# A change to a kernel

A Trainium2 kernel in raw Bass. Each change is traced through the code before it is run; then its result is given, and at the end why.

## The inputs

From the reference program:

~~~python
kernel_name = 'mk_prb_d2_jaxref_r8_6b1a92'
~~~

The reference program's inputs, by name, type and shape:

~~~text
L0_attn_hidden_states: float32 [2, 1024, 256]
L0_attn_W_qkvz: float32 [256, 12288]
L0_attn_W_ba: float32 [256, 64]
L0_attn_conv_w: float32 [8192, 4]
L0_attn_dt_bias: float32 [32]
L0_attn_A_log: float32 [32]
L0_attn_norm_w: float32 [128]
L0_attn_W_out: float32 [4096, 256]
L0_ffn_W_r: float32 [8, 256]
L0_ffn_b_r: float32 [8]
L0_ffn_W1: float32 [1024, 256]
L0_ffn_b1: float32 [1024]
L0_ffn_W2: float32 [256, 1024]
L0_ffn_b2: float32 [256]
L0_ffn_A1: float32 [8, 8, 256]
L0_ffn_B1: float32 [8, 1024, 8]
L0_ffn_A2: float32 [8, 8, 1024]
L0_ffn_B2: float32 [8, 256, 8]
L1_attn_Wq: float32 [16, 256]
L1_attn_Wk: float32 [16, 256]
L1_attn_Wog: float32 [256, 256]
L1_attn_Wig: float32 [256, 256]
L1_attn_Wo: float32 [256, 256]
L1_attn_g_norm_w: float32 [256]
L1_ffn_w_gate: float32 [256, 1024]
L1_ffn_w_up: float32 [256, 1024]
L1_ffn_w_down: float32 [1024, 256]
~~~

## The kernel

This version passes the check below. Parts that the changes do not touch are left out, as marked.

~~~python
from contextlib import ExitStack, contextmanager
import concourse.bass as bass
from concourse import mybir
F32 = mybir.dt.float32
U32 = mybir.dt.uint32
ALU = mybir.AluOpType
ACT = mybir.ActivationFunctionType
AX = mybir.AxisListType
P = 128
B, T, D = 2, 1024, 256
KT = D // P
C = T // P
NT = B * C
HK, HV, DK = 16, 32, 128
U = 4
STEPS = HK * C
PAIRS = STEPS // 2
# ... lines 18 to 20 left out
H = P // 2
MAT = H * (H + 1)
LN_EPS = 1e-5
class Step:
    def __init__(self, i, off):
        self.i, self.off = i, off
        self.live = i is not None or 0 <= off < STEPS
# ... lines 28 to 30 left out
    def at(self, scale=1, add=0):
        return self.count(scale * self.off + add, scale * SLOTS)
    def done(self, back=0):
        return self.at(1, 1 - back)
    def part(self, j, back=0):
        return self.at(2, j + 1 - back)
    def pairs(self, scale=1, add=0):
        return self.count(scale * (self.off // 2) + add, scale * SLOTS // 2)
# ... lines 39 to 43 left out
    def back(self, lag):
        return Step(self.i, self.k - lag)
# ... lines 46 to 48 left out
def phase_semaphores(nc):
    held = []
    def new(name):
        held.append(nc.alloc_semaphore(name))
        return held[-1]
    yield new
    nc.clear_and_free_semaphores(held)
    nc.all_engine_barrier()
def masks(nc, ctx):
    sb = lambda n, s, d=F32: ctx.enter_context(nc.sbuf_tensor(n, s, d))
# ... lines 59 to 66 left out
    made = ctx.enter_context(nc.semaphore("masks_made"))
    rows_made = ctx.enter_context(nc.semaphore("rows_made"))
    m["made"] = made
    with nc.Block() as block:
        @block.gpsimd
        def _(pool):
            for k in ("ident", "le", "gt", "ones", "row0", "row1"):
                last = pool.memset(m[k][:], 1.0 if k in ("le", "gt", "ones") else 0.0)
            last.then_inc(made, 1)
            pool.wait_ge(made, 1)
            pool.memset(m["row0"][0:H, :], 1.0).then_inc(rows_made, 1)
            pool.wait_ge(rows_made, 1)
            pool.memset(m["row1"][H:P, :], 1.0).then_inc(rows_made, 1)
# ... lines 80 to 84 left out
            pool.affine_select(out=m["gt"][:], in_=m["gt"][:], compare_op=ALU.is_ge, fill=0.0,
                               base=-1, pattern=[[-1, P]], channel_multiplier=1).then_inc(made, 1)
            pool.wait_ge(made, 2)
    return m
def delta_rule(nc, ins, m, l2, hd, acc, xn, xnT, gates, rows):
    S_P, S_S, S_F, S_L, S_D, S_E = 0, 1, 2, 6, 7, 8
    RING = 8
    with ExitStack() as ctx:
        sb = lambda n, sh, d=F32: ctx.enter_context(nc.sbuf_tensor(n, sh, d))
        ev = ctx.enter_context(phase_semaphores(nc))
# ... lines 95 to 99 left out
        conv = [sb(f"conv{h}", [P, 2, 4, B, H]) for h in range(2)]
        ykq = [sb(f"ykq{r}", [P, 2, 4, B, H]) for r in range(4)]
        yv = sb("yv", [P, 2, 4, B, H])
# ... lines 103 to 106 left out
        le4 = sb("le4", [P, U, H])
        rowb = [sb(f"rowb{r}", [P, U, H]) for r in range(2)]
        ET = sb("ET", [P, U, H])
        ETm = sb("ETm", [P, U, H])
        ETn = sb("ETn", [P, U, H])
        lower = sb("lower", [64, 16, 16])
        N = [sb(f"N{r}", [P, U, H]) for r in range(RING)]
        attn = [sb(f"attn{r}", [P, U, H]) for r in range(RING)]
# ... lines 115 to 121 stand in the diff
        Wb = sb("Wb", [64, 16, 16])
# ... lines 123 to 130 stand in the diff
        oq = [sb(f"oq{r}", [P, U, P]) for r in range(2)]
        zz = [sb(f"zz{r}", [P, B, 256]) for r in range(2)]
        gat = sb("gat", [P, U, P])
        gatn = sb("gatn", [P, U, P])
# ... lines 135 to 144 stand in the diff
        pKU = [bank[6 + b][:, 0:256].rearrange("p (v n) -> p v n", v=2) for b in range(B)]
        pAU = bU[3]
        half = (slice(0, H), slice(H, P))
        nd = nc.dram_tensor("blk_n", (4 * U * MAT,), F32, kind="Internal").ap()
        td = nc.dram_tensor("blk_t", (4 * U * MAT,), F32, kind="Internal").ap()
        wd = nc.dram_tensor("blk_w", (4 * U * MAT,), F32, kind="Internal").ap()
        def part_of(d, h):
# ... lines 152 to 157 stand in the diff
            "setup", "wz_in", "wo_in", "nw_in", "tz_in", "n_out", "blk_in", "t_out", "t_in", "w_out",
            "w_in"))
        (pa_mm, pb_mm, z_mm, kq_tp, v_tp, gram_mm, ks_mm, qs_mm, u_mm, up_mm, au_mm, g_tp, out_mm) = (
# ... lines 161 to 167 stand in the diff
        (acc_rdy, R_rdy, zz_rdy, y_rdy, Us_rdy, N_rdy, S_rdy, o_rdy, gat_rdy, attn_rdy) = (ev(n) for n in (
            "acc_rdy", "R_rdy", "zz_rdy", "y_rdy", "Us_rdy", "N_rdy", "S_rdy", "o_rdy", "gat_rdy", "attn_rdy"))
        tap_a = {k: ev(f"tap{k}a_rdy") for k in (2, 1, 0)}
        tap_b = {k: ev(f"tap{k}b_rdy") for k in (2, 1, 0)}
        (gs_rdy, ET_rdy, halo_rdy, sse_rdy, nrm_rdy, nn_rdy, der_rdy, o1_rdy, o2_rdy, o3_rdy, sc_rdy) = (
            ev(n) for n in ("gs_rdy", "ET_rdy", "halo_rdy", "sse_rdy", "nrm_rdy", "nn_rdy", "der_rdy",
                            "o1_rdy", "o2_rdy", "o3_rdy", "sc_rdy"))
        lower_rdy, ETn_rdy, le4_rdy = ev("lower_rdy"), ev("ETn_rdy"), ev("le4_rdy")
        rowb_in, rel_rdy = [ev(f"rowb{r}_in") for r in range(2)], ev("rel_rdy")
        base_in, tmp_rdy, row_rdy, base_rdy = ev("base_in"), ev("tmp_rdy"), ev("row_rdy"), ev("base_rdy")
        ln_st, ln_mv, ln_ve, ln_rs, ln_xn, ln_tp, ln_out = (ev("ln1_" + n) for n in (
            "st", "mv", "ve", "rs", "xn", "tp", "out"))
        qk_mm, qk_out = ev("ln1_qk_mm"), ev("ln1_qk_out")
# ... lines 181 to 183 left out
        ROWS = 14
# ... lines 185 to 192 left out
        def ends(eng, s, sem, t, back=0):
            if s.i is None:
                wait(eng, sem, min(t.done(back), STEPS))
        def upto(s, val):
            return min(val, STEPS) if s.i is None else val
        def held(eng, val):
            if not isinstance(val, int):
                eng.to_reg(val)
            return val
        def wait(eng, sem, val):
            if not (isinstance(val, int) and val <= 0):
                eng.wait_ge(sem, val)
        def last_chunk(s, back):
            return s.off(back) - (STEPS - C) if s.i is None and s.off(back) >= STEPS - C else None
# ... lines 207 to 210 left out
        with nc.Block() as block:
            @block.sync
            def _(sp):
# ... lines 214 to 219 left out
                for h in range(2):
                    sp.dma_start(part_of(td, h), zeros).then_inc(tz_in, 16)
                    sp.dma_start(part_of(wd, h), zeros).then_inc(tz_in, 16)
                def key_weights(s):
# ... lines 224 to 227 left out
                    sp.wait_ge(m["made"], 2)
# ... lines 229 to 232 left out
                    sp.dma_start(ckq[:, 0:1, :], cw[:, bass.ds(t.head(1, HK), 1), :]).then_inc(wkq_in, 16)
                    sp.dma_start(ckq[:, 1:2, :], cw[:, h, :]).then_inc(wkq_in, 16)
                def gate_weights(s):
# ... lines 236 to 239 left out
                    sp.wait_ge(m["made"], 2)
                    wait(sp, z_mm, free)
                    sp.dma_start(wz[:], wq[:, :, bass.ds(t.head(), 1), 4 * P:6 * P]).then_inc(wz_in, 16)
                def out_weights(s):
# ... lines 244 to 247 left out
                    sp.wait_ge(m["made"], 2)
                    wait(sp, out_mm, free)
                    sp.dma_start(wout[:], wo[:, bass.ds(t.head(2), 2), :]).then_inc(wo_in, 16)
                def decays(s):
# ... lines 252 to 255 left out
                    sp.wait_ge(m["made"], 2)
                    sp.wait_ge(hd["rows_out"], 64)
                    wait(sp, exp_rdy, free)
                    for b in range(B):
                        sp.dma_start(rowb[t.c % 2][half[b]].rearrange("p (s v) n -> p s (v n)", s=2),
                                     rows[t.c, b, :, bass.ds(t.head(), 1), :].rearrange("s h n -> s (h n)").partition_broadcast(H)
                                     ).then_inc(rowb_in[t.c % 2], 16)
                def value_weights(s):
                    t = s.back(S_P - 1)
                    if not t.live or t.c != 1 or (t.i is None and t.off < C):
                        return
                    free = held(sp, t.at(1, -1))
                    sp.wait_ge(m["made"], 2)
                    wait(sp, y_rdy, free)
                    h = bass.ds(t.head(), 1)
                    sp.dma_start(wv[:], wq[:, :, h, 2 * P:4 * P]).then_inc(wv_in, 16)
                    sp.dma_start(cv[:], cw[:, bass.ds(t.head(2, 2 * HK), 2), :]).then_inc(wv_in, 16)
                def base_out(s):
# ... lines 274 to 281 stand in the diff
                    wait(sp, t_in, before)
                    sp.wait_ge(tz_in, 64)
# ... lines 284 to 290 stand in the diff
                    wait(sp, x16_mm, solved)
                    for b in range(B):
                        sp.dma_start(Tp[r][half[b]].rearrange("p c u n -> p (c u) n"),
                                     matrices(td, 0, 2 * U, b)).then_inc(t_in, 16)
                    sp.wait_ge(m["made"], 2)
# ... lines 296 to 303 stand in the diff
                        return
                    made, read = held(sp, t.done()), held(sp, t.pairs(16))
                    sp.wait_ge(m["made"], 2)
                    wait(sp, N_rdy, made)
                    wait(sp, blk_in, read)
                    for b in range(B):
                        sp.dma_start(matrices(nd, U * (t.c % 2), U, b), N[t.c % RING][half[b]]).then_inc(n_out, 16)
                def base_load(s):
# ... lines 312 to 314 left out
                    sent, free = held(sp, t.at(32, 32)), held(sp, t.pairs())
                    sp.wait_ge(m["made"], 2)
                    wait(sp, n_out, sent)
                    wait(sp, base_rdy, free)
                    sp.dma_start(Bk[:], blocks(nd)).then_inc(blk_in, 16)
                def body(s):
                    base_load(s)
                    decays(s)
                    key_weights(s)
                    value_weights(s)
                    gate_weights(s)
                    out_weights(s)
                    base_out(s)
# ... lines 328 to 334 stand in the diff
                pool.memset(mhalf[:], -0.5)
                pool.memset(mkX[:], -1.0)
                pool.wait_ge(m["made"], 2)
                for u in range(U):
                    last = pool.tensor_copy(le4[half[0], u, :], m["le"][half[0], half[0]])
                last.then_inc(le4_rdy, 1)
                pool.wait_ge(le4_rdy, 1)
                for u in range(U):
                    last = pool.tensor_copy(le4[half[1], u, :], m["le"][half[1], half[1]])
# ... lines 344 to 356 left out
                def step_gates(s):
# ... lines 358 to 360 left out
                    pool.wait_ge(m["made"], 2)
                    wait(pool, S_rdy, t.part(1, 16))
                    pool.tensor_copy(gs[t.c][:].rearrange("p k u -> p (k u)"),
                                     gflat[:, bass.ds(t.at(NKIND * U), NKIND * U)]).then_inc(gs_rdy, 1)
                def derive(s):
# ... lines 366 to 369 left out
                    made, free = held(pool, t.done()), held(pool, t.done(8))
                    pool.wait_ge(m["made"], 2)
                    pool.wait_ge(ssq_rdy, made)
                    wait(pool, gatn_rdy, free)
                    pool.tensor_scalar(y[:, SSE, :], y[:, SSQ, :], 4e-6, None, ALU.add).then_inc(sse_rdy, 1)
# ... lines 375 to 380 left out
                    pool.tensor_tensor(y[:, CC, :].rearrange("p (b v) -> p b v", b=B),
                                       gs[t.c][:, BETA, :].rearrange("p (b v) -> p b v", b=B),
                                       y[:, NN, 0:2].unsqueeze(2).broadcast_to([P, B, 2]), ALU.mult).then_inc(der_rdy, 1)
                def causal(s):
# ... lines 385 to 388 left out
                    wait(pool, attn_rdy, t.done(1))
# ... lines 390 to 399 left out
                def halo(s):
# ... lines 401 to 405 left out
                    pool.wait_ge(m["made"], 2)
# ... lines 407 to 410 left out
                    else:
                        pool.tensor_copy(h[:, :, 0, :, 0:3], h[:, :, 3, :, H:H + 3]).then_inc(halo_rdy, 1)
                def out_scale(s):
# ... lines 414 to 421 left out
                    pool.wait_ge(m["made"], 2)
                    pool.wait_ge(o1_rdy, t.done())
                    pool.tensor_scalar(y[:, O2, :], y[:, O1, :], 1.0 / DK, 16e-6 * DK, ALU.mult,
                                       ALU.add).then_inc(o2_rdy, 1)
# ... lines 426 to 429 left out
                def base_start(t):
                    read, sent, begun, ones = (held(pool, v) for v in (
                        t.pairs(16, 16), t.pairs(16), t.pairs(2, 1), t.pairs(2, 2)))
                    pool.wait_ge(m["made"], 2)
                    pool.wait_ge(blk_in, read)
                    wait(pool, t_out, sent)
                    wait(pool, w_out, sent)
                    pool.tensor_tensor(Tb[:], Bk[:].rearrange("p j i -> p i j"), lower[:], ALU.mult).then_inc(base_in, 1)
                    pool.wait_ge(m["made"], 2)
# ... lines 439 to 441 left out
                def base_row(t, j):
                    tmp = btmp[:, 0:(15 - j) * j].rearrange("p (i c) -> p i c", c=j)
                    if j > 1:
                        pool.wait_ge(row_rdy, t.pairs(ROWS, j - 1))
# ... lines 446 to 448 left out
                    pool.wait_ge(tmp_rdy, t.pairs(ROWS, j))
# ... lines 450 to 469 left out
                def base_last(s):
# ... lines 471 to 475 left out
                    pool.wait_ge(m["made"], 2)
                    pool.wait_ge(row_rdy, t.pairs(ROWS, ROWS))
                    pool.tensor_copy(Wb[:], Tb[:].rearrange("p i c -> p c i")).then_inc(base_rdy, 1)
                def norm_scale(s):
# ... lines 480 to 484 left out
                    pool.tensor_scalar(lrs[:, two], lmv[:, two, 1], LN_EPS, None, ALU.add).then_inc(ln_ve, 1)
# ... lines 486 to 501 left out
            def _(pe):
# ... lines 503 to 512 left out
                def queries(s, h):
# ... lines 514 to 517 left out
                    for b in range(B):
                        i = pe.matmul(bank[7][half[b], 256:512], kq_of(t)[:, 1, quarter(t, h), b, :],
                                      S[:, 2 * b:2 * b + 2, :].rearrange("p v n -> p (v n)"), start=True, stop=True)
                    i.then_inc(qs_mm, 1)
                def x16(s):
                    t = s.back(S_L)
                    if not t.live:
                        return
                    T, Nt = Tp[t.c // 2 % 2][:, t.c % 2], N[t.c % RING]
                    loaded, before = held(pe, t.pairs(32, 32)), held(pe, t.done(1))
# ... lines 528 to 549 stand in the diff
                    if not t.live:
# ... lines 551 to 560 stand in the diff
                    if not t.live:
                        return
# ... lines 563 to 571 stand in the diff
                    if not t.live:
                        return
                    y = kq_of(t)
                    wait(pe, y_rdy, t.pairs(2, 1))
                    wait(pe, kd_rdy, t.done(1))
                    wait(pe, attn_rdy, t.done(1))
                    wait(pe, gT_rdy, t.done(S_E + 1 - S_F))
                    for j in range(2):
                        for h in range(2):
                            i = pe.transpose(bU[2][:, 2 * j + h], y[:, j, quarter(t, h)].rearrange("p b n -> p (b n)"), m["ident"][:])
                    i.then_inc(kq_tp, 1)
                def causal(s):
# ... lines 584 to 587 left out
                    wait(pe, attn_rdy, t.done(1))
# ... lines 589 to 595 left out
                def values(s):
# ... lines 597 to 599 left out
                    wait(pe, y_rdy, t.pairs(2, 2))
# ... lines 601 to 606 left out
                def project(s, j):
# ... lines 608 to 615 left out
                    if j:
                        wait(pe, acc_rdy, t.done(S_E + 1))
                        ends(pe, s, vb_rdy, t, S_F + 1)
                        ends(pe, s, braw_rdy, t, 1)
                    else:
                        wait(pe, zz_rdy, upto(s, t.done(S_L + 1)))
# ... lines 622 to 628 left out
                def zproj(s, h):
# ... lines 630 to 632 left out
                    if h == 0:
                        pe.wait_ge(wz_in, t.head(16, 16))
                        wait(pe, araw_rdy, upto(s, t.done(-S_L)))
# ... lines 636 to 642 left out
                def solve(s, h):
# ... lines 644 to 646 left out
                    ready, solved = held(pe, t.part(h)), held(pe, t.done())
                    pe.wait_ge(m["made"], 2)
                    wait(pe, R_rdy, ready)
                    wait(pe, w3_rdy, solved)
# ... lines 651 to 665 left out
                def attend(s, h):
# ... lines 667 to 669 left out
                    solved, made, read = held(pe, t.part(h)), held(pe, t.done()), held(pe, t.done(1))
                    pe.wait_ge(m["made"], 2)
                    wait(pe, Us_rdy, solved)
                    wait(pe, attn_rdy, made)
# ... lines 674 to 679 left out
                def gated_tp(s):
# ... lines 681 to 684 left out
                    wait(pe, kd_rdy, upto(s, t.done(S_F - S_E)))
                    wait(pe, attn_rdy, upto(s, t.done(S_F - S_E)))
# ... lines 687 to 692 left out
                def project_out(s):
# ... lines 694 to 698 left out
                    wait(pe, vb_rdy, upto(s, t.done(S_F - S_E)))
# ... lines 700 to 704 left out
                def norm_tp(s):
                    c = last_chunk(s, S_E + 3)
                    if c is None or c >= C:
                        return
                    pe.wait_ge(ln_xn, c + 1)
                    pe.wait_ge(kd_rdy, STEPS)
                    pe.wait_ge(gT_rdy, min(STEPS - C + c + 4, STEPS))
                    if c:
                        pe.wait_ge(ln_out, c)
                    for k in range(KT):
                        for h in range(2):
                            i = pe.transpose(bU[2][:, 2 * k + h], xn[:, 2 * c + h, k * P:(k + 1) * P], m["ident"][:])
                    i.then_inc(ln_tp, 1)
                def low_rank(s):
                    c = last_chunk(s, S_E + 4)
# ... lines 720 to 726 stand in the diff
                        n = 2 * c + h
                        for k in range(KT):
                            i = pe.matmul(bank[5][:, 32 * h:32 * h + 32], xnT[:, k, n * P:(n + 1) * P], l2["wqkT"][:, k, :],
                                          start=(k == 0), stop=(k == KT - 1))
                    i.then_inc(qk_mm, 1)
                def body(s):
                    keys(s, 0)
# ... lines 734 to 759 left out
            def _(act):
                act.wait_ge(setup, 4)
                act.wait_ge(nw_in, 16)
                def silu(s):
# ... lines 764 to 768 left out
                    if t.c % 2:
                        wait(act, v_tp, t.at(1, -1))
                    else:
                        wait(act, qs_mm, t.at(2, -12))
# ... lines 773 to 776 left out
                def ztanh(s):
# ... lines 778 to 782 left out
                    act.activation(zz[t.c % 2][:], bB[1], ACT.Tanh, scale=0.5).then_inc(zt_rdy, 1)
# ... lines 784 to 801 left out
                def clamp(s):
# ... lines 803 to 805 left out
                    act.wait_ge(rowb_in[t.c % 2], t.pairs(32, 32))
# ... lines 807 to 882 left out
                def low_rank_ev(s):
# ... lines 884 to 887 left out
                    act.activation(l2["qk"][:, 2 * c:2 * c + 2, :].rearrange("p n d -> p (n d)"), bank[5][:, 0:64],
                                   ACT.Copy).then_inc(qk_out, 1)
# ... lines 890 to 908 left out
            def _(dve):
# ... lines 910 to 914 left out
                def accumulate(s):
# ... lines 916 to 920 left out
                    dve.tensor_tensor(a, a, bank[0][:], ALU.add).then_inc(acc_rdy, 1)
                def norm_stats(s):
# ... lines 923 to 925 left out
                    dve.wait_ge(acc_rdy, STEPS - C + c + 1)
# ... lines 927 to 942 left out
                def rhs(s, h):
# ... lines 944 to 949 left out
                    for v in range(2):
                        u = 2 * h + v
                        i = dve.scalar_tensor_tensor(out=R[:, u, :], in0=pKS[:, v], scalar=gs[t.c][:, NGAM, u:u + 1],
                                                     in1=vb[t.c % RING][:, u, :], op0=ALU.mult, op1=ALU.add)
                    i.then_inc(R_rdy, 1)
                def gate(s):
# ... lines 956 to 958 left out
                    dve.wait_ge(zt_rdy, t.done())
                    z = zz[t.c % 2]
                    dve.scalar_tensor_tensor(out=z[:], in0=z[:], scalar=1.0, in1=bB[1], op0=ALU.add,
                                             op1=ALU.mult).then_inc(zz_rdy, 1)
                def xev16(s):
                    t = s.back(S_L)
                    if not t.live:
# ... lines 966 to 992 stand in the diff
                        return
                    y = (yv if t.c % 2 else kq_of(t))[:].rearrange("p j c b n -> p (j c b n)")
                    dve.wait_ge(tanh_rdy, t.done())
                    dve.scalar_tensor_tensor(out=y, in0=y, scalar=1.0,
                                             in1=conv[t.c % 2][:].rearrange("p j c b n -> p (j c b n)"), op0=ALU.add,
                                             op1=ALU.mult).then_inc(y_rdy, 1)
                def uscale(s, h):
# ... lines 1000 to 1005 left out
                    dve.tensor_tensor(Us[:, two], pU, ty[t.c][:, CC, two].unsqueeze(2).broadcast_to([P, 2, P]),
                                      ALU.mult).then_inc(Us_rdy, 1)
                def strict(s):
# ... lines 1009 to 1013 left out
                    wait(dve, x16_mm, t.done(RING))
                    wait(dve, n_out, t.at(32, 32 - 32 * RING))
                    split = lambda a: a.rearrange("p (s v) n -> p s v n", s=2)
                    dve.tensor_tensor(split(N[t.c % RING][:]), split(ETn[:]),
                                      pGram[:, :, 0, :].unsqueeze(2).broadcast_to([P, 2, 2, H]), ALU.mult).then_inc(N_rdy, 1)
                def attention(s):
# ... lines 1020 to 1026 left out
                    dve.tensor_tensor(split(attn[t.c % RING][:]), split(ETm[:]),
                                      pGram[:, :, 1, :].unsqueeze(2).broadcast_to([P, 2, 2, H]), ALU.mult).then_inc(attn_rdy, 1)
# ... lines 1029 to 1039 left out
                def output(s):
# ... lines 1041 to 1046 left out
                    dve.tensor_tensor(gat[:], oq[t.c % 2][:], pAU, ALU.add).then_inc(o_rdy, 1)
# ... lines 1048 to 1051 left out
                def tap(s, j, ks):
# ... lines 1053 to 1058 left out
                    for k in ks:
                        if k < 2:
                            dve.wait_ge(done[k + 1], t.done())
                        y = conv[h][:, j].rearrange("p c b n -> p (c b) n")
                        dve.scalar_tensor_tensor(out=y, in0=raw[h][:, j, :, :, k:k + H].rearrange("p c b n -> p (c b) n"),
                                                 scalar=cw[:, j, k:k + 1], in1=y, op0=ALU.mult,
                                                 op1=ALU.add).then_inc(done[k], 1)
                def body(s):
                    rhs(s, 0)
# ... lines 1068 to 1073 stand in the diff
                    update(s, 0)
                    silu(s)
                    tap(s, 0, (2,))
                    rhs(s, 1)
                    strict(s)
                    add_w2(s)
                    uscale(s, 1)
# ... lines 1081 to 1089 left out
ER, FT = E8 * RK, FFN // P
GA = ER + E8
def routed_tiles(nc, ctx):
    sb = lambda n, sh, d=F32: ctx.enter_context(nc.sbuf_tensor(n, sh, d))
# ... lines 1094 to 1100 left out
def front(nc, ins, m, l2, r, hd, x, xn, xnT):
# ... lines 1102 to 1104 left out
    with ExitStack() as ctx:
        tmp = lambda n, sh, d=F32: ctx.enter_context(nc.sbuf_tensor(n, sh, d))
        sem = ctx.enter_context(phase_semaphores(nc))
# ... lines 1108 to 1127 left out
        half = tmp("ln_half", [P, NT])
# ... lines 1129 to 1149 left out
        with nc.Block() as block:
# ... lines 1151 to 1183 left out
            def _(pool):
                sb_, leb, gtb, midb = sameb, l2["leb"], l2["gtb"], l2["midb"]
                pool.iota(ii[:], pattern=[[1, E8]], base=0, channel_multiplier=0)
                pool.memset(half[:], -0.5).then_inc(pool_rdy, 1)
# ... lines 1188 to 1202 left out
                pool.tensor_scalar(rstd[:], mv[:, :, 1], LN_EPS, None, ALU.add).then_inc(ve_rdy, 1)
                pool.wait_ge(ve_rdy, 1)
                pool.tensor_tensor(rstd[:], rstd[:], half[:], ALU.pow).then_inc(rstd_rdy, 1)
# ... lines 1206 to 1217 left out
            def _(pe):
                def bank(g):
# ... lines 1220 to 1304 left out
            def _(act):
                def bank(g):
# ... lines 1307 to 1348 left out
            def _(v):
                over = lambda t: t.unsqueeze(2).broadcast_to([P, NT, E8])
                rows = lambda t: t[:].unsqueeze(1).broadcast_to([P, NT, E8])
# ... lines 1352 to 1376 left out
                v.tensor_reduce(mx[:], pr[:], AX.X, ALU.add).then_inc(r_dve, 1)
# ... lines 1378 to 1408 left out
                v.tensor_tensor(rd[:], m["ident"][:].unsqueeze(1).broadcast_to([P, NT, P]),
                                rs[:].unsqueeze(2).broadcast_to([P, NT, P]), ALU.mult).then_inc(r_rd, 1)
# ... lines 1411 to 1416 left out
def routed_loop(nc, ins, m, l2, r, hd, x, xn, xnT, gates, rows):
    w1T, w2A, b1c, b2r, b1a, b1d, b2m, topw, wsum, sel, z1T, rb, wba, dtb, alog = (r[k] for k in (
        "w1T", "w2A", "b1c", "b2r", "b1a", "b1d", "b2m", "topw", "wsum", "sel", "z1T", "rb", "wba", "dtb", "alog"))
    with ExitStack() as ctx:
        sb = lambda n, sh, d=F32: ctx.enter_context(nc.sbuf_tensor(n, sh, d))
        sem = ctx.enter_context(phase_semaphores(nc))
# ... lines 1423 to 1451 left out
        with nc.Block() as block:
            @block.tensor
            def _(pe):
# ... lines 1455 to 1486 left out
                def down(n):
                    s, at = n // 4, n % 4 * P
# ... lines 1489 to 1575 left out
            def _(v):
                def start_sum(n):
                    if n >= 2:
                        v.wait_ge(x_rdy, n - 1)
                    v.scalar_tensor_tensor(out=yacc[n % 2][:], in0=b2r[:], scalar=wsum[:, n:n + 1], in1=x[:, n, :],
                                           op0=ALU.mult, op1=ALU.add).then_inc(y_rdy, 1)
                def sums(g):
# ... lines 1583 to 1586 left out
                    v.tensor_tensor(part, part, psB[:, g % 2, :], ALU.add).then_inc(s1_rdy, 1)
                def both(g):
# ... lines 1589 to 1594 left out
                    v.tensor_tensor(part, part, h0[s % 2][:, f, :], ALU.add).then_inc(hb_rdy, 1)
                def masked(n):
# ... lines 1597 to 1600 left out
                    v.tensor_tensor(z2[n % 2][:], psY[:, n % 2, D:D + 2 * ER].rearrange("p (k e r) -> p k e r", e=E8, r=RK),
                                    sel[:, n].unsqueeze(3).broadcast_to([P, 2, E8, RK]), ALU.mult).then_inc(z2_rdy, 1)
# ... lines 1603 to 1607 left out
                def weighted(n):
                    v.wait_ge(y_rdy, n + 1)
                    v.wait_ge(ub_mm, n + 1)
                    v.scalar_tensor_tensor(out=yacc[n % 2][:], in0=psY[:, n % 2, 0:D], scalar=topw[:, n:n + 1],
                                           in1=yacc[n % 2][:], op0=ALU.mult, op1=ALU.add).then_inc(yw_rdy, 1)
                def end_sum(n):
                    v.wait_ge(yw_rdy, n + 1)
                    v.wait_ge(y_mm, n + 1)
                    v.tensor_tensor(x[:, n, :], yacc[n % 2][:], psZ[:, P:P + D], ALU.add).then_inc(x_rdy, 1)
                def gate_sum():
# ... lines 1618 to 1620 left out
                    v.tensor_tensor(xa[:], bav[:, :, :, 2:4],
                                    dtb[:].rearrange("p (a h q) -> p a h q", a=1, q=2).broadcast_to([P, NT, HK, 2]),
                                    ALU.add).then_inc(dve_rdy, 1)
                def gate_log():
                    v.wait_ge(act_rdy, 4)
                    v.scalar_tensor_tensor(out=l1[:], in0=xa[:].rearrange("p n h q -> p (n h q)"), scalar=0.0, in1=l1[:],
                                           op0=ALU.max, op1=ALU.add).then_inc(gate_self, 1)
# ... lines 1628 to 1632 left out
                def gate_out():
                    gf = gth[:].rearrange("p n h q -> p (n h q)")
                    v.tensor_scalar(gf, gf, 1.0, 0.5, ALU.add, ALU.mult).then_inc(gate_self, 1)
# ... lines 1636 to 1639 left out
                def gate_end():
# ... lines 1641 to 1645 left out
                    v.memset(steps[:, :, C - 1, DEC:GLAST1 + 1, 2:4], 0.0).then_inc(gate_self, 1)
# ... lines 1647 to 1670 left out
def second_layer(nc, ins, m, l2, x, xn, xnT, out):
    DQ, H2 = 16, 64
    F, FT = 1024, 8
    with ExitStack() as ctx:
        sb = lambda n, sh, d=F32: ctx.enter_context(nc.sbuf_tensor(n, sh, d))
        sem = ctx.enter_context(phase_semaphores(nc))
        wg = sb("wg", [P, KT, F])
        wu = sb("wu", [P, KT, F])
        wd = sb("wd", [P, FT, D])
# ... lines 1680 to 1683 left out
        with ExitStack() as c2:
            tmp = lambda n, sh: c2.enter_context(nc.sbuf_tensor(n, sh, F32))
# ... lines 1686 to 1694 left out
            pe_s, act_s, dve_s, pk_zero = (c2.enter_context(nc.semaphore("ag_" + n)) for n in ("pe", "act", "dve", "zero"))
            with nc.Block() as block:
                @block.sync
                def _(sp):
                    sp.dma_start(wg[:], ins["L1_ffn_w_gate"].rearrange("(k p) f -> p k f", p=P)).then_inc(wide_in, 16)
                    sp.dma_start(wu[:], ins["L1_ffn_w_up"].rearrange("(k p) f -> p k f", p=P)).then_inc(wide_in, 16)
                    sp.dma_start(wd[:], ins["L1_ffn_w_down"].rearrange("(t p) d -> p t d", p=P)).then_inc(wide_in, 16)
# ... lines 1702 to 1732 left out
                def _(v):
# ... lines 1734 to 1739 left out
                    v.tensor_reduce(sm[:], q[:], AX.X, ALU.add).then_inc(dve_s, 1)
# ... lines 1741 to 1745 left out
                    v.tensor_scalar(kf, kf, 1.0, 0.5, ALU.add, ALU.mult).then_inc(dve_s, 1)
# ... lines 1747 to 1762 left out
        at = sb("at", [P, P])
        S = sb("a_S", [2 * DQ, D])
# ... lines 1765 to 1787 left out
        bU, bH, bY, bT, bA, bO = (ctx.enter_context(nc.psum_tensor("t_" + i, [P, 512], F32)) for i in (
# ... lines 1789 to 1796 left out
        a_rdy, c_rdy, w_rdy, w2_rdy, w3_rdy, k_rdy, hs_rdy = (sem("sp_" + n) for n in (
# ... lines 1798 to 1802 left out
        def wait(eng, s, val):
            if val > 0:
                eng.wait_ge(s, val)
        with nc.Block() as block:
# ... lines 1807 to 1826 left out
            def _(pe):
# ... lines 1828 to 1854 left out
                def attend(n):
# ... lines 1856 to 1858 left out
                    pe.matmul(bO[:, 0:D], at[:], xn[:, n, :], start=False, stop=True).then_inc(o_mm, 1)
# ... lines 1860 to 1921 left out
            def _(s):
# ... lines 1923 to 1952 left out
                def size(n, i):
                    s.wait_ge(h_rdy[i], n + 1)
                    wait(s, c_rdy, n)
                    half = slice(i * 512, (i + 1) * 512)
                    s.activation(a[:, half], h[n % 2][:, half], ACT.Abs).then_inc(a_rdy, 1)
# ... lines 1958 to 1981 left out
            def _(v):
                a4 = a[:].rearrange("p (g j) -> p g j", j=4)
                v.wait_ge(init, 1)
                def accumulate(n):
                    v.wait_ge(y_mm, n + 1)
                    v.scalar_tensor_tensor(out=x[:, n, :], in0=bY[:, 0:D], scalar=0.5, in1=x[:, n, :], op0=ALU.mult,
                                           op1=ALU.add).then_inc(x_rdy, 1)
                def mean(n):
                    v.wait_ge(ss_rdy, n + 1)
                    wait(v, rs_rdy, n)
                    v.tensor_scalar(s1[:], ss[n % 2][:], 1.0 / D, LN_EPS, ALU.mult, ALU.add).then_inc(s1_rdy, 1)
# ... lines 1993 to 2005 left out
                def hidden(n, i):
# ... lines 2007 to 2014 left out
                    v.tensor_tensor(h[n % 2][:, i * 512:(i + 1) * 512], hg[:, i, :], bU[:], ALU.mult).then_inc(h_rdy[i], 1)
                def causal(n):
                    v.wait_ge(a_mm, n + 1)
                    wait(v, o_mm, n)
                    v.tensor_tensor(at[:], bA[:, 0:P], leb[:], ALU.mult).then_inc(at_rdy, 1)
                def state(n):
                    v.wait_ge(s_mm, n + 1)
                    wait(v, s_rdy, n)
                    v.scalar_tensor_tensor(out=S[:], in0=S[:], scalar=GL[:, n:n + 1], in1=bA[0:2 * DQ, 0:D],
                                           op0=ALU.mult, op1=ALU.add).then_inc(s_rdy, 1)
                def sparsify(n):
                    v.wait_ge(a_rdy, 2 * n + 2)
                    wait(v, w3_rdy, n)
# ... lines 2028 to 2035 left out
                    v.tensor_tensor(wins[:, :, 2:4], wins[:, :, 2:4], d2[:], ALU.subtract).then_inc(w2_rdy, 1)
                    v.wait_ge(w2_rdy, n + 1)
                    v.tensor_tensor(wins[:, :, 0:1], wins[:, :, 0:1], d3[:], ALU.add)
                    v.tensor_tensor(wins[:, :, 3:4], wins[:, :, 3:4], d3[:], ALU.subtract).then_inc(w3_rdy, 1)
                    v.wait_ge(w3_rdy, n + 1)
# ... lines 2041 to 2059 left out
def build(nc, ins, out):
    with ExitStack() as ctx:
        sb = lambda n, sh, d=F32: ctx.enter_context(nc.sbuf_tensor(n, sh, d))
# ... lines 2063 to 2075 left out
        with ExitStack() as c2:
            gates = c2.enter_context(nc.sbuf_tensor("gates", [P, STEPS, NKIND, U], F32))
            rows = nc.dram_tensor("decay_rows", (C, B, 2, HK, P), F32, kind="Internal").ap()
# ... lines 2079 to 2133 left out
~~~

## The check

Each version is built for the chip and then run in the instruction-level simulator with its race detector on. The run must end, and the outputs must be finite and agree with the reference within bounds. A version can fail by a data race, a semaphore race, a deadlock, NaN or inf, wrong values, a read of memory that it has not written, or a refusal by the build. The simulator fills memory that was never written with NaN and refuses most reads of bytes that still belong to an earlier tile.

## Change 1, to the kernel above

~~~diff
--- before.py
+++ after.py
@@ -115,7 +115,8 @@
         kd = [sb(f"kd{r}", [P, U, P]) for r in range(RING)]
         vb = [xn[:, 2 * r:2 * r + 2, :].rearrange("p n (v d) -> p (n v) d", v=2) for r in range(RING)]
         Tp = [sb(f"Tp{r}", [P, 2, U, 64]) for r in range(2)]
-        Wp = [sb(f"Wp{r}", [P, 2, U, 64]) for r in range(2)]
+        Wp = [sb(f"Wp{r}", [P, 3, 2, 2, 64]) for r in range(2)]
+        TURNED, W_V0, W_V1 = range(3)
         Wf = [sb(f"Wf{r}", [P, U, H]) for r in range(2)]
         Bk = sb("Bk", [64, 16, 16])
         Tb = sb("Tb", [64, 16, 16])
@@ -123,8 +124,9 @@
         btmp = sb("btmp", [64, 64])
         mkX = sb("mkX", [P, P])
         mkP = sb("mkP", [P, 64])
-        Xs = sb("Xs", [P, U, 64])
-        Wk = [sb(f"Wk{r}", [P, U, 64]) for r in range(2)]
+        Xs = sb("Xs", [P, 2, 2, 64])
+        Xh = sb("Xh", [P, 2, 64])
+        Wk = [sb(f"Wk{r}", [P, 2, 2, 64]) for r in range(2)]
         S = sb("S", [P, U, P])
         R = sb("R", [P, U, P])
         Us = sb("Us", [P, U, P])
@@ -135,10 +137,12 @@
         gT = sb("gT", [P, U, P])
         junk = sb("sq_kq", [P, U, P], mybir.dt.bfloat16)
         junkg = sb("sq_gat", [P, U, P], mybir.dt.bfloat16)
-        bank = [ctx.enter_context(nc.psum_tensor(f"bank{i}", [P, 512], F32)) for i in range(8)]
-        bU = [b[:].rearrange("p (u n) -> p u n", u=U) for b in bank]
-        bB = [b[:].rearrange("p (b n) -> p b n", b=B) for b in bank]
-        pX, pW = (bank[4][:, 256 * h:256 * h + 256].rearrange("p (u n) -> p u n", u=U) for h in range(2))
+        series = ctx.enter_context(nc.psum_tensor("series", [P, 2, 512], F32))
+        bank = [series[:, i - 4] if i in (4, 5) else ctx.enter_context(nc.psum_tensor(f"bank{i}", [P, 512], F32))
+                for i in range(8)]
+        bU = [b[:, :].rearrange("p (u n) -> p u n", u=U) for b in bank]
+        bB = [b[:, :].rearrange("p (b n) -> p b n", b=B) for b in bank]
+        pX, pXh, pW = (series[:, :, P * q:P * q + P].rearrange("p j (s n) -> p j s n", s=2) for q in range(3))
         pGram = bank[2][:, 0:256].rearrange("p (s j n) -> p s j n", s=2, j=2)
         pKS, pU = (bank[6][:, 256 * h:256 * h + 256].rearrange("p (v n) -> p v n", v=2) for h in range(2))
         pQS = bank[7][:, 256:512].rearrange("p (v n) -> p v n", v=2)
@@ -152,6 +156,8 @@
             return bass.AP(tensor=d.tensor, offset=h * 2 * U * MAT, ap=[[2 * U * MAT // P, P], [1, 2 * U * MAT // P]])
         def matrices(d, first, n, b):
             return bass.AP(tensor=d.tensor, offset=(2 * first + b) * MAT, ap=[[H, H], [2 * MAT, n], [1, H]])
+        def of_v(d, b, v, n):
+            return bass.AP(tensor=d.tensor, offset=(2 * v + b) * MAT, ap=[[H, H], [4 * MAT, n], [1, H]])
         def blocks(d):
             return bass.AP(tensor=d.tensor, offset=0, ap=[[16 * (H + 1), 64], [H, 16], [1, 16]])
         (setup, wz_in, wo_in, nw_in, tz_in, n_out, blk_in, t_out, t_in, w_out, w_in) = (ev(n) for n in (
@@ -161,7 +167,7 @@
             ev(n) for n in ("pa_mm", "pb_mm", "z_mm", "kq_tp", "v_tp", "gram_mm", "ks_mm", "qs_mm", "u_mm",
                             "up_mm", "au_mm", "g_tp", "out_mm"))
         (x16_mm, w1_mm, w2_mm, w3_mm) = (ev(n) for n in ("x16_mm", "w1_mm", "w2_mm", "w3_mm"))
-        (xs_rdy, w1_rdy, w2_rdy, w3_rdy) = (ev(n) for n in ("xs_rdy", "w1_rdy", "w2_rdy", "w3_rdy"))
+        (xs_rdy, xh_rdy, w1_rdy, w2_rdy, w3_rdy) = (ev(n) for n in ("xs_rdy", "xh_rdy", "w1_rdy", "w2_rdy", "w3_rdy"))
         (tanh_rdy, zt_rdy, oq_rdy, ssq_rdy, exp_rdy, kd_rdy, vb_rdy, ssg_rdy, araw_rdy, braw_rdy, gT_rdy, gatn_rdy) = (
             ev(n) for n in ("tanh_rdy", "zt_rdy", "oq_rdy", "ssq_rdy", "exp_rdy", "kd_rdy", "vb_rdy", "ssg_rdy",
                             "araw_rdy", "braw_rdy", "gT_rdy", "gatn_rdy"))
@@ -274,8 +280,8 @@
                     t = s.back(S_F + 3)
                     if not t.live or t.c % 2:
                         return
-                    rows, made, before, sent, solved = (held(sp, v) for v in (
-                        t.pairs(ROWS, ROWS), t.pairs(1, 1), t.pairs(32), t.pairs(16, 16), t.at(1, -2)))
+                    rows, made, before, w_before, sent, solved = (held(sp, v) for v in (
+                        t.pairs(ROWS, ROWS), t.pairs(1, 1), t.pairs(32), t.pairs(96), t.pairs(16, 16), t.at(1, -2)))
                     r = t.c // 2 % 2
                     sp.wait_ge(m["made"], 2)
                     wait(sp, row_rdy, rows)
@@ -284,7 +290,7 @@
                     sp.dma_start(blocks(td), Tb[:]).then_inc(t_out, 16)
                     sp.wait_ge(m["made"], 2)
                     wait(sp, base_rdy, made)
-                    wait(sp, w_in, before)
+                    wait(sp, w_in, w_before)
                     sp.dma_start(blocks(wd), Wb[:]).then_inc(w_out, 16)
                     sp.wait_ge(m["made"], 2)
                     wait(sp, t_out, sent)
@@ -296,8 +302,9 @@
                     wait(sp, w_out, sent)
                     wait(sp, w3_rdy, solved)
                     for b in range(B):
-                        sp.dma_start(Wp[r][half[b]].rearrange("p c u n -> p (c u) n"),
-                                     matrices(wd, 0, 2 * U, b)).then_inc(w_in, 16)
+                        sp.dma_start(Wp[r][half[b], W_V0].rearrange("p c s n -> p (c s) n"), of_v(wd, b, 0, 4)).then_inc(w_in, 16)
+                        sp.dma_start(Wp[r][half[b], W_V1].rearrange("p c s n -> p (c s) n"), of_v(wd, b, 1, 4)).then_inc(w_in, 16)
+                        sp.dma_start(Wp[r][half[1 - b], TURNED].rearrange("p c s n -> p (c s) n"), of_v(wd, b, 1, 4)).then_inc(w_in, 16)
                 def dump(s):
                     t = s.back(S_F)
                     if not t.live:
@@ -328,7 +335,7 @@
                     dump(s)
                 pipeline(sp, body)
                 sp.wait_ge(t_in, 32 * PAIRS)
-                sp.wait_ge(w_in, 32 * PAIRS)
+                sp.wait_ge(w_in, 96 * PAIRS)
             @block.gpsimd
             def _(pool):
                 pool.memset(S[:], 0.0).then_inc(setup, 1)
@@ -528,22 +535,33 @@
                     pe.wait_ge(m["made"], 2)
                     wait(pe, t_in, loaded)
                     wait(pe, w3_rdy, before)
-                    for u in range(U):
-                        for h in half:
-                            i = pe.matmul(pX[h, u], Nt[h, u, :], T[h, u, :], start=True, stop=True)
+                    c = last_chunk(s, S_E + 5)
+                    if c is not None:
+                        pe.wait_ge(qk_out, c + 1)
+                    for j in range(2):
+                        for b in range(B):
+                            p, u = half[b], 2 * j
+                            pe.matmul(pX[p, 0, j], Nt[p, u, :], T[p, u, :], start=True, stop=True)
+                            pe.matmul(pX[half[1 - b], 1, j], Nt[p, u + 1, :], T[p, u + 1, :], start=True, stop=True)
+                    for j in range(2):
+                        for p in half:
+                            u = 2 * j + 1
+                            i = pe.matmul(pXh[p, 0, j], Nt[p, u, :], T[p, u, :], start=True, stop=True)
                     i.then_inc(x16_mm, 1)
                 def w1(s):
                     t = s.back(S_L)
                     if not t.live:
                         return
-                    W = Wp[t.c // 2 % 2][:, t.c % 2]
-                    loaded, done = held(pe, t.pairs(32, 32)), held(pe, t.done())
+                    W = Wp[t.c // 2 % 2][:, :, t.c % 2]
+                    loaded, done = held(pe, t.pairs(96, 96)), held(pe, t.done())
                     pe.wait_ge(m["made"], 2)
                     wait(pe, w_in, loaded)
                     wait(pe, xs_rdy, done)
-                    for u in range(U):
-                        for h in half:
-                            i = pe.matmul(pW[h, u], Xs[h, u, :], W[h, u, :], start=True, stop=True)
+                    for j in range(2):
+                        for b in range(B):
+                            p, q = half[b], half[1 - b]
+                            pe.matmul(pW[p, 0, j], Xs[p, 0, j, :], W[p, W_V0, j, :], start=True, stop=True)
+                            i = pe.matmul(pW[p, 1, j], Xs[q, 1, j, :], W[q, TURNED, j, :], start=True, stop=True)
                     i.then_inc(w1_mm, 1)
                 def w2(s):
                     t = s.back(S_L)
@@ -551,10 +569,13 @@
                         return
                     done = held(pe, t.done())
                     pe.wait_ge(m["made"], 2)
+                    wait(pe, xh_rdy, done)
                     wait(pe, w1_rdy, done)
-                    for u in range(U):
-                        for h in half:
-                            i = pe.matmul(pX[h, u], Xs[h, u, :], Wk[0][h, u, :], start=True, stop=True)
+                    for j in range(2):
+                        for b in range(B):
+                            p, q = half[b], half[1 - b]
+                            pe.matmul(pX[p, 1, j], Xs[p, 0, j, :], Wk[0][p, 0, j, :], start=True, stop=True)
+                            i = pe.matmul(pX[q, 0, j], Xh[p, j, :], Wk[0][p, 1, j, :], start=True, stop=True)
                     i.then_inc(w2_mm, 1)
                 def w3(s):
                     t = s.back(S_L)
@@ -563,9 +584,11 @@
                     done = held(pe, t.done())
                     pe.wait_ge(m["made"], 2)
                     wait(pe, w2_rdy, done)
-                    for u in range(U):
-                        for h in half:
-                            i = pe.matmul(pW[h, u], Xs[h, u, :], Wk[1][h, u, :], start=True, stop=True)
+                    for j in range(2):
+                        for b in range(B):
+                            p, q = half[b], half[1 - b]
+                            pe.matmul(pW[p, 0, j], Xs[p, 0, j, :], Wk[1][p, 1, j, :], start=True, stop=True)
+                            i = pe.matmul(pW[p, 1, j], Xs[q, 1, j, :], Wk[1][q, 0, j, :], start=True, stop=True)
                     i.then_inc(w3_mm, 1)
                 def front_tp(s):
                     t = s.back(S_F - 1)
@@ -720,7 +743,7 @@
                     if c is None or c >= C:
                         return
                     pe.wait_ge(ln_out, c + 1)
-                    pe.wait_ge(attn_rdy, STEPS)
+                    pe.wait_ge(w3_rdy, min(STEPS - C + c + S_E + 4 - S_L + 1, STEPS))
                     if c:
                         pe.wait_ge(qk_out, c)
                     for h in range(2):
@@ -966,27 +989,36 @@
                         return
                     dve.wait_ge(x16_mm, t.done())
                     wait(dve, w3_mm, t.done(1))
-                    dve.tensor_tensor(Xs[:], pX, mkP[:].unsqueeze(1).broadcast_to([P, U, 64]), ALU.mult
+                    dve.tensor_tensor(Xs[:], pX, mkP[:].unsqueeze(1).unsqueeze(1).broadcast_to([P, 2, 2, 64]), ALU.mult
                                       ).then_inc(xs_rdy, 1)
+                def xev_home(s):
+                    t = s.back(S_L)
+                    if not t.live:
+                        return
+                    dve.wait_ge(x16_mm, t.done())
+                    wait(dve, w2_mm, t.done(1))
+                    dve.tensor_tensor(Xh[:], pXh[:, 0], mkP[:].unsqueeze(1).broadcast_to([P, 2, 64]), ALU.mult
+                                      ).then_inc(xh_rdy, 1)
                 def add_w1(s):
                     t = s.back(S_L)
                     if not t.live:
                         return
                     dve.wait_ge(w1_mm, t.done())
-                    dve.tensor_tensor(Wk[0][:], Wp[t.c // 2 % 2][:, t.c % 2], pW, ALU.add).then_inc(w1_rdy, 1)
+                    dve.tensor_tensor(Wk[0][:], Wp[t.c // 2 % 2][:, W_V0:W_V1 + 1, t.c % 2], pW, ALU.add).then_inc(w1_rdy, 1)
                 def add_w2(s):
                     t = s.back(S_L)
                     if not t.live:
                         return
                     dve.wait_ge(w2_mm, t.done())
-                    dve.tensor_tensor(Wk[1][:], Wp[t.c // 2 % 2][:, t.c % 2], pX, ALU.add).then_inc(w2_rdy, 1)
+                    dve.tensor_tensor(Wk[1][:], Wp[t.c // 2 % 2][:, TURNED:W_V0 + 1, t.c % 2], pX, ALU.add).then_inc(w2_rdy, 1)
                 def add_w3(s):
                     t = s.back(S_L)
                     if not t.live:
                         return
                     dve.wait_ge(w3_mm, t.done())
                     wait(dve, u_mm, t.part(1, 4))
-                    dve.tensor_tensor(Wf[t.c % 2][:], Wp[t.c // 2 % 2][:, t.c % 2], pW, ALU.add).then_inc(w3_rdy, 1)
+                    dve.tensor_tensor(Wf[t.c % 2][:].rearrange("p (s v) n -> p v s n", s=2),
+                                      Wp[t.c // 2 % 2][:, W_V0:W_V1 + 1, t.c % 2], pW, ALU.add).then_inc(w3_rdy, 1)
                 def silu(s):
                     t = s.back(S_S)
                     if not t.live:
@@ -1068,6 +1100,7 @@
                     accumulate(s)
                     xev16(s)
                     uscale(s, 0)
+                    xev_home(s)
                     gate(s)
                     add_w1(s)
                     output(s)
~~~

### Trace

1. The hunks, in order.
- `Wp` grows to [P, 3, 2, 2, 64] with slots `TURNED`, `W_V0`, `W_V1` = 0, 1, 2.
- `Xs` and `Wk` become [P, 2, 2, 64]; `Xh` is new.
- `series` [P, 2, 512] supplies `bank[4]` and `bank[5]`; `pX`, `pXh`, `pW` take columns 0:128, 128:256, 256:384 of both banks.
- `of_v` is a new DRAM view; `xh_rdy` a new semaphore.
- `base_out` gets `w_before = t.pairs(96)` and six `Wp` loads; the final wait becomes `96 * PAIRS`.
- `x16`, `w1`, `w2`, `w3` are rewritten; `x16` gains a `qk_out` wait.
- `low_rank` waits on `w3_rdy` in place of `attn_rdy`.
- DVE: `xev16`, `add_w1..3` are reshaped; `xev_home` is added to the body.

2. Space. PSUM: `series` holds 2 banks and six single tensors hold the rest, 8 in total as before. SBUF grows by 2 × 1024 B for `Wp` (2048 to 3072 B each) and 512 B for `Xh`; the total cannot be formed from the printed lines.

3. Does the `w_in` count agree? Three DMAs × 2 values of b × 16 = 96 per pair. Pair 0: `w_before` = 0, skipped; `w1` waits for 96. Pair 1: 96 before the `wd` write, `w1` waits for 192. Pair 63: `w1` waits for 6144 = 96 × 64, equal to the final wait. Loads of pair k+1 are issued only after `wait(sp, w_in, w_before)`, so each waited value is met only by the full set of that pair.

4. `of_v` bounds and meaning. `matrices(wd, 0, 8, b)` gave matrix index 2(4c+u)+b. `of_v` gives 2v+b+4k with k = 2c+s, which equals 2(4c+2s+v)+b, so u = 2s+v, matching `"p (s v) n"`. Largest offset: 15 × 4160 + 63 × 64 + 63 = 66495, below 66560. All three slots are written on both halves, since `TURNED` goes to `half[1 - b]` for b = 0, 1. `TURNED` on half q holds v=1 of the batch that lives on the other half.

5. Values, with A0 = (b, v=0) and A1 = (b, v=1), p = half[b], q the other half.
- `x16`: `pX[p,0]` = X of A0; `pX[q,1]` = X of A1, turned; `pXh[p,0]` = X of A1, at home.
- `w1`: `pW[p,0]` = Xs[p,0]ᵀ W_V0, `pW[p,1]` = Xs[q,1]ᵀ TURNED[q], both operands A1 on q. `add_w1` adds `W_V0:W_V1+1`, so `Wk[0][p,v]` is right.
- `w2`: `pX[p,1]` = A0 term, `pX[q,0]` = Xhᵀ Wk[0][p,1], the A1 term on q. `add_w2` adds `TURNED` to slot 0 and `W_V0` to slot 1, which match.
- `w3`: `pW[p,0]` uses `Wk[1][p,1]` (A0), `pW[p,1]` uses `Xs[q,1]`, `Wk[1][q,0]` (A1). `add_w3` writes through `p v s n`.
The algebra equals the old one provided `mkP` is the same on both halves; its fill is left out.

6. Row tiles sharing a bank × quadrant. The Trainium skill ("PSUM — Partial Sum Buffer") states that writes from different row tiles into one bank × quadrant collide. Row tile is the operand half, column tile the output half.
- `x16`: bank 4 gets (p, p) for `pX` and `pXh`; bank 5 gets row p, column q.
- `w1`, `w3`: bank 4 (p, p); bank 5 row q, column p.
- `w2`: bank 5 (p, p); bank 4 row p, column q.
Inside each group every bank × half has one row tile. Between groups the row tile changes, and the DVE waits (`xs_rdy`, `w1_rdy`, `w2_rdy`, `w3_rdy`) sit between them. All matmuls carry `start=True, stop=True`, so cleared bits harm nothing.

7. PE against DVE on banks 4 and 5. `xev16` reads both banks after `x16_mm`; `w1` waits `xs_rdy`; `add_w1` waits `w1_mm`; `w2` waits `xh_rdy` and `w1_rdy`; the next `x16` waits `w3_rdy` at `done(1)`. One access is new: `xev_home` reads `pXh[:, 0]`, bank 4 columns 128:256 on all partitions. Is it kept apart from `w1`, which writes `pW[p, 0, j]`, bank 4 columns 256:384 on both halves?
- `xev_home` waits `x16_mm` at `t.done()` and `w2_mm` at `t.done(1)`, the previous step's `w2`.
- `w1` waits `w_in` and `xs_rdy` at `done`; `xh_rdy` is waited only in `w2`.
- The DVE body order is `xev16`, `uscale(s, 0)`, `xev_home`, so `xs_rdy` does not cover `xev_home`.
- First live step: `x16_mm` = 1, `xev16` makes `xs_rdy` = 1, PE may run `w1`, DVE runs `xev_home` (`uscale` is not live yet). Step 64 repeats this with `xs_rdy` = 65, and the last with 128.
- An indirect order could come from PE waits placed before `w1`; the PE body order is left out. `uscale(s, 0)` waits on lines left out. In the passing kernel `add_w1` follows `gate` and needs `w1_mm`, and a PE wait issued ahead of `w1` on a DVE increment after `xev_home` could only be `zz_rdy` from `gate`. The printed `project` waits `zz_rdy` at `t.done(S_L + 1)`, which is this trip's `gate` (on the first live step the value is 0 and the wait is skipped); its place in the PE body is left out.
The same skill page states that a TensorE write and a VectorE read on one bank × quadrant collide even at disjoint columns. On the printed lines nothing orders these two: a bank conflict on bank 4.

8. SBUF reuse of `Xh`. `xev_home` overwrites it after `w2_mm` of the previous step, its only reader; `w2` reads it after `xh_rdy`. That closes. `Xs` keeps `w3_mm` at `done(1)`.

9. Bank 5 against `low_rank`. With S_E = 8 and S_L = 6, `low_rank` for c runs at s.off = 120 + c + 12 = 132 + c and waits `w3_rdy` ≥ min(127 + c, 128). c = 0: `x16` of t = 126 belongs to the same trip, and its `add_w3` gives 127. `x16` at s.off = 133 (t = 127) has `last_chunk(s, 13)` = 0 and waits `qk_out` ≥ 1, so the ACT read of columns 0:64 ends first. c = 1 waits 128. Whether `w3` precedes `low_rank` in the PE body, which avoids a deadlock, is left out. Whether any line left out also uses bank 5 cannot be seen here.

10. Operand legality. `series[:, i - 4]` is an AP and the views use `b[:, :]`. DVE reads of `pX` step 512 elements across two banks in one partition, with three free dims and one PSUM input. Each matmul output is 64 columns in one bank, and both operands start on the same half. No refusal follows from these lines.

11. Weighing. Counts, bounds, values and row tiles close. The one open item is step 7: `w1` writing bank 4 while `xev_home` reads it, with no `xh_rdy` wait in `w1`, on every live step from the first. Unprinted users of bank 5 would add to the same class. A pass needs an unseen ordering or a detector that goes by address. The forecast is a data race as a PSUM bank conflict.

Verdict before the run: it fails with a data race (chance of passing: 36 in 100).

### Result

The version failed with a data race.

~~~text
PsumBankConflict: PSUM bank conflict (core 0): PE WRITE(series) and the earlier DVE READ(series) both use PSUM bank 0, partitions 0-31, and nothing orders them: the earlier instruction is DVE instruction #344 and engine PE is only synchronized with DVE instructions through #343.
Prior Instruction I-13337 : DVE TensorTensor wait:S[x16_mm]>=1 out=[dt.float32@Xh_set:[[128, 128], [1, 128]]] in=[dt.float32@series_set+128:[[1024, 128], [1, 128]], dt.float32@mkP_set:[[64, 128], [0, 2], [1, 64]]] op=AluOpType.mult  update:S[xh_rdy]++1
Current Instruction I-5927 :  PE Matmult wait:S[xs_rdy]>=1 out=[dt.float32@series_set+256:[[1024, 64], [1, 64]]] in=[dt.float32@Wp0_set+256:[[768, 64], [1, 64]], dt.float32@Xs_set:[[256, 64], [1, 64]]] start_tensor_calc=True stop_tensor_calc=True tile_size=(64, 64) tile_position=(0, 0) 
~~~

## Trying a fix

Step 7 found it: DVE #344 is `xev_home` (`xh_rdy`), and PE, waiting on `xs_rdy`, is synchronized only through #343. `w1` must wait on `xh_rdy`. Moving `xev_home` ahead of `uscale(s, 0)` keeps that wait clear of `u_mm`, whose PE place is left out.

~~~diff
--- before.py
+++ after.py
@@ -558,4 +558,5 @@
                     wait(pe, w_in, loaded)
                     wait(pe, xs_rdy, done)
+                    wait(pe, xh_rdy, done)
                     for j in range(2):
                         for b in range(B):
@@ -1100,6 +1101,6 @@
                     accumulate(s)
                     xev16(s)
+                    xev_home(s)
                     uscale(s, 0)
-                    xev_home(s)
                     gate(s)
                     add_w1(s)
~~~

The `xh_rdy` wait puts the read of `pXh` before the first `w1` write on every step. Beyond what `xs_rdy` stands behind, which `w1` waited for already, `xev_home` now needs only the current `x16_mm` and an older `w2_mm`, both already behind the PE before `w1`, so no wait cycle arises. No count or space changes. The remaining risk is a fault that the conflict hid: likely bank 5 against `low_rank` or an unprinted user, or the unseen fill of `mkP`. Chance of passing: 82 in 100.

The patched version passed the check.

The run confirms the wait in `w1`; the patched version was not run on a chip. It cures the fault; `w1` gives up starting beside `xev_home`. "`w1` must wait on `xh_rdy`" is too strong: with `xev_home` ahead of `xev16`, `xs_rdy` would cover both reads. That `uscale` waits on `u_mm` is a guess at left-out lines, so the move's need is unproven. The wait in `w2` is now redundant.

## Why change 1 failed

The rule comes from the Trainium skill, "PSUM — Partial Sum Buffer": two engines on one bank × quadrant collide even at disjoint columns. In the earlier passing kernel `xev16` was the one reader of the `x16` result, so `wait(pe, xs_rdy, done)` covered it. By the same page a chip raises `PSUM_COLLISION` and the reader mostly gets wrong data, here `Xh`, whenever the two overlap.

The trace in hindsight. Step 7 decided it, with the right pair, bank and first-step counts. Step 6 is false in one clause: the row tile of a bank × half changes only from `w1` to `w2` and from `w2` to `w3`, while `x16` to `w1` and `w3` to the next `x16` keep it; this is harmless. Step 7's exclusion of an indirect order rested on the left-out PE body order and the left-out waits of `uscale`; the message settles that doubt, and the doubt in step 11 about a detector that goes by address. Step 5 (fill of `mkP`), step 9 (PE order, any unseen user of bank 5) and step 2 (SBUF total) also rested on left-out lines. The patched version leaves what those steps weighed as it was and passes, so none of it fails in the simulator check.

To carry over. When a change adds a VectorE or ScalarE access of a PSUM view, list the accesses of the other engines to any column of the same bank × quadrant, reads included, and check that each is ordered before or after it, by its own semaphore, by that of a later compute instruction or drain of the same engine, or through a chain of waits or a draining barrier. It is not enough to check the matmul that consumes the result of a read.
